# A change to a kernel

A Trainium2 kernel in raw Bass. Each change is traced through the code before it is run; then its result is given, and at the end why.

## The inputs

From the reference program:

~~~python
kernel_name = 'mk_xattn_ffn_d4_seqx_r4_7d67ff'
~~~

The reference program's inputs, by name, type and shape:

~~~text
x: float32 [8, 256, 256]
ctx_1024: float32 [8, 256, 256]
mask_BxS2_bk0: bool [8, 256]
L0_xattn_rms_scale: float32 [256]
L0_xattn_q_w: float32 [4, 256, 64]
L0_xattn_kv_w: float32 [2, 1, 256, 64]
L0_xattn_out_w: float32 [4, 64, 256]
L0_ffn_Wg: float32 [256, 8]
L0_ffn_W1: float32 [8, 256, 512]
L0_ffn_b1: float32 [8, 512]
L0_ffn_W2: float32 [8, 512, 256]
L0_ffn_b2: float32 [8, 256]
L1_xattn_Wq: float32 [256, 256]
L1_xattn_bq: float32 [256]
L1_xattn_Wk: float32 [256, 256]
L1_xattn_bk: float32 [256]
L1_xattn_Wv: float32 [256, 256]
L1_xattn_bv: float32 [256]
L1_xattn_Wo: float32 [256, 256]
L1_xattn_bo: float32 [256]
L1_ffn_gate_W: float32 [256, 8]
L1_ffn_gate_b: float32 [8]
L1_ffn_W1: float32 [8, 256, 512]
L1_ffn_b1: float32 [8, 512]
L1_ffn_W2: float32 [8, 512, 256]
L1_ffn_b2: float32 [8, 256]
L1_ffn_ln_gamma: float32 [256]
L1_ffn_ln_beta: float32 [256]
L2_xattn_ig_kernel: float32 [768, 4]
L2_xattn_ig_bias: float32 [4]
L2_xattn_fg_kernel: float32 [768, 4]
L2_xattn_fg_bias: float32 [4]
L2_xattn_outnorm_weight: float32 [4, 64]
L2_ffn_W_r: float32 [256, 256]
L2_ffn_W_k: float32 [256, 256]
L2_ffn_W_v: float32 [256, 256]
L2_ffn_mu_r: float32 [256]
L2_ffn_mu_k: float32 [256]
L3_xattn_Wq: float32 [256, 256]
L3_xattn_bq: float32 [256]
L3_xattn_Wk: float32 [256, 256]
L3_xattn_bk: float32 [256]
L3_xattn_Wv: float32 [256, 256]
L3_xattn_bv: float32 [256]
L3_xattn_Wo: float32 [256, 256]
L3_xattn_bo: float32 [256]
L3_ffn_router_w: float32 [8, 256]
L3_ffn_router_b: float32 [8]
L3_ffn_W: float32 [8, 256, 512]
L3_ffn_V: float32 [8, 256, 512]
L3_ffn_W_out: float32 [8, 512, 256]
~~~

## The kernel

This version passes the check below. Parts that the changes do not touch are left out, as marked.

~~~python
from contextlib import ExitStack
import numpy as np
import concourse.bass as bass
from concourse import mybir
F32 = mybir.dt.float32
BF16 = mybir.dt.bfloat16
I32 = mybir.dt.int32
U32 = mybir.dt.uint32
U8 = mybir.dt.uint8
ALU = mybir.AluOpType
ACT = mybir.ActivationFunctionType
AX = mybir.AxisListType
P = 128
B, S, D = 8, 256, 256
TPB = S // P
NT = B * TPB
# ... lines 17 to 20 left out
R = 128
# ... lines 22 to 25 left out
for _name, _width in (("ident", P), ("before", P), ("ones", P), ("upto", P), ("restart", P), ("head", 8),
                      ("iota", 8), ("even", 1), ("odd", 1), ("even8", 1), ("odd8", 1), ("pick", 4 * P), ("region", 8), ("token", NT), ("pads", 3), ("half", 16), ("cosq", S), ("sinq", S), ("cosk", S), ("sink", S)):
# ... lines 28 to 30 left out
PRIMED = 1
MINUS_ONES = float(np.array([0xBF80BF80], np.uint32).view(np.float32)[0])
def prime(eng, *sems):
    for sem in sems:
        eng.sem_inc(sem, PRIMED)
# ... lines 36 to 41 left out
    def sem(n):
        made.append(nc.alloc_semaphore(name + n))
        return made[-1]
    return sem
class Chain:
    def __init__(self, eng, sem, base=0):
        self.eng, self.sem, self.base, self.n = eng, sem, base, 0
    def __call__(self, ins):
        self.n += 1
        ins.then_inc(self.sem, 1)
        self.eng.wait_ge(self.sem, self.base + self.n)
# ... lines 53 to 65 left out
def over_batches(eng, front, pair, pairs, finish):
# ... lines 67 to 76 left out
    with eng.Fori(0, B // 2 - 1) as two:
# ... lines 78 to 84 left out
def after(eng, sem, count):
    if count > 0:
        eng.wait_ge(sem, count)
def mha_block(nc, G, layer, ctx_t):
# ... lines 89 to 99 left out
    with ExitStack() as ctx:
        sb = lambda n, shape, dt=F32: ctx.enter_context(nc.sbuf_tensor(name + n, shape, dt))
        sem = semaphores(nc, ctx, name)
# ... lines 103 to 110 left out
        pieces_dram = nc.dram_tensor(name + "pieces_dram", (2, 3, D, S), BF16, kind="Internal").ap()
# ... lines 112 to 143 left out
        def _(sync):
# ... lines 145 to 153 left out
            def lay(b, i):
                after(sync, t_done, HEADS * (b - RING + 1))
                sync.wait_ge(written[i], 16 * (b + 1))
                rows = pieces_dram[i].rearrange("j (e h) s -> (j e) h s", h=HEADS)
                at = 0
                for first, count in (((j, 1) for j in STACK_Q) if i == 0 else ((0, 3), (0, 2), (0, 1))):
                    sync.dma_start(stack[at:at + count * DH, b % RING, i, :, :],
                                   rows[first * DH:(first + count) * DH]).then_inc(stack_landed[b % RING], 16)
                    at += count * DH
            def lay_top(half):
                b, hf = divmod(half, 2)
                sync.wait_ge(top_ready, half + 1)
                for j in range(3):
                    sync.dma_start(stack[ROWS + j:ROWS + j + 1, b % RING, 0, 8 * hf:8 * hf + 8, :].rearrange("o h s -> o (h s)"),
                                   top_pieces[:, half % 2, j, :]).then_inc(top_landed[hf], 16)
            def front(b, half):
# ... lines 170 to 172 left out
                if half is not None:
                    lay_top(half)
# ... lines 175 to 186 left out
        def _(pool):
# ... lines 188 to 199 left out
            def top_pieces_of(half):
                pool.wait_ge(maxT_ready, half + 1)
                after(pool, top_landed[half % 2], 48 * (half // 2))
                source, piece = top[:, half % 2, :], lambda j: top_pieces[:, half % 2, j, :]
# ... lines 204 to 207 left out
                pool.wait_ge(top_ready, half + 1)
            def front(b, half):
                if b < B:
                    pieces_of(b, 1, kT, k_ready)
                if half is not None:
                    top_pieces_of(half)
# ... lines 214 to 223 left out
        def _(act):
# ... lines 225 to 244 left out
            def maxima_turned(half):
                act.wait_ge(maxT_done, half + 1)
                after(act, top_ready, half - 1)
                act.copy(top[:, half % 2, :], ps_x[0:HEADS, 0:P]).then_inc(maxT_ready, 1)
# ... lines 249 to 289 left out
        def _(vector):
            if G.moments_made:
                vector.sem_inc(var_ready, 1)
# ... lines 293 to 359 left out
        def _(pe):
# ... lines 361 to 406 left out
            def turn_maxima(half):
                pe.wait_ge(max_ready, 8 * (half + 1))
                b, hf = divmod(half, 2)
                if hf:
                    pe.wait_ge(xnT_ready, min(b + 3, B))
                    pe.wait_ge(maxT_ready, half)
                else:
                    pe.wait_ge(xnT_ready, 2)
                    after(pe, encT_ready, b - 1)
                    after(pe, maxT_ready, half)
                pe.transpose(ps_x[0:HEADS, 0:P], nmax[:, half % 2, :, :].rearrange("p h k -> p (h k)"), ident).then_inc(maxT_done, 1)
# ... lines 418 to 521 left out
SPARE = E * REGION
TOKENS = B * S
ROW = D + 16
TOK, TO = D, D + 1
class Dispatch:
    def __init__(self, nc, G, ctx, name, layer, joint, capacity, turned_in, logits_in, counts_in):
        sb = lambda n, shape, dt=F32: ctx.enter_context(nc.sbuf_tensor(name + n, shape, dt))
        sem = semaphores(nc, ctx, name)
        self.G, self.joint, self.capacity = G, joint, capacity
# ... lines 531 to 559 left out
    def begin(self, vector):
# ... lines 561 to 563 left out
        self.chain(vector, vector.tensor_copy(self.src[:, :, TOK], self.G.const("token")))
# ... lines 565 to 585 left out
        to = self.turned_in[b % len(self.turned_in)]
# ... lines 587 to 601 left out
        at, n = {"rank": (0, TPB * self.W * E), "total": (64, self.W * E)}[part]
        return self.counts_in[:, at:at + n]
    def route(self, pe, b):
        to = self.small(b, "logits")
# ... lines 606 to 635 left out
        before, ones = self.G.const("before"), self.G.const("ones")
# ... lines 637 to 650 left out
                                                ALU.add))
        self.chain(vector, vector.tensor_tensor(flat(self.running[:, :, :]), flat(self.running[:, :, :]),
                                                self.small(b, "total"), ALU.add))
        rank = self.rank[:, :, :, :]
        if self.joint:
            rank = rank.to_broadcast([P, TPB, 2, E])
        self.chain(vector, vector.tensor_tensor(self.picked[:, :, :, :], self.chosen[:, q, :, 0:2, :], rank, ALU.mult))
        self.chain(vector, vector.tensor_reduce(self.slot[:, pair, :], self.picked[:, :, :, :], AX.X, ALU.add))
        from_ = self.expert[:, pair, 0:1] if self.joint else self.slot[:, pair, 1:2]
        vector.tensor_copy(self.src[:, pair, TO:TO + 1], from_)
        vector.tensor_copy(self.slots[:, pair, :], self.slot[:, pair, :]).then_inc(self.placed, 1)
    def scatter(self, pool, b):
        pool.wait_ge(self.placed, b + 1)
        for t in (TPB * b, TPB * b + 1):
            for k in range(2 if self.joint else 1):
                pool.indirect_dma_start(self.G.rows[0][:, :], bass.IndirectOffsetOnAxis(self.slots[:, t, k:k + 1], 0),
                                        self.src[:, t, :], None).then_inc(self.scattered, 16)
    @property
    def all_scattered(self):
        return 16 * NT * (2 if self.joint else 1)
    def bound(self, vector):
        chain = lambda ins: self.chain(vector, ins)
        region = self.G.const("region").unsqueeze(1).to_broadcast([P, self.W, E])
        tiles, first = self.tiles[:, :, :], self.first[:, :, :]
        chain(vector.tensor_tensor(tiles, self.running[:, :, :], region, ALU.subtract))
        if self.capacity:
            chain(vector.tensor_scalar(tiles, tiles, float(self.capacity), None, ALU.min))
        chain(vector.tensor_scalar(tiles, tiles, float(R - 1), 1.0 / R, ALU.add, ALU.mult))
        chain(vector.tensor_scalar(self.tiles_i[:, :, :], tiles, -0.498, None, ALU.add))
        chain(vector.tensor_scalar(tiles, self.tiles_i[:, :, :], 1.0, None, ALU.max))
        for k in range(self.W):
            ins = vector.tensor_tensor_scan(self.first[:, k, :], self.G.const("ones")[:, 0:E], self.tiles[:, k, :], 0.0,
                                            ALU.mult, ALU.add)
        chain(ins)
        vector.tensor_copy(self.bounds[:, :, 0, :], first)
        vector.tensor_copy(self.bounds[:, :, 2, :], self.running[:, :, :])
        chain(vector.tensor_tensor(first, first, tiles, ALU.subtract))
        chain(vector.scalar_tensor_tensor(out=tiles, in0=region, scalar=1.0 / R, in1=first, op0=ALU.mult, op1=ALU.subtract))
        vector.tensor_copy(self.bounds[:, :, 1, :], tiles).then_inc(self.bounds_ready, 1)
    def pad(self, eng, n, pads):
        for e in range(E):
            at = eng.value_load(self.bounds[0:1, n, 2, e:e + 1], min_val=0, max_val=SPARE - R)
            eng.dma_start(self.G.rows[n][bass.ds(at, R), :], pads[:, :]).then_inc(self.padded, 16)
class Pass:
    def __init__(self, sem, p):
        s = lambda n: sem(f"{n}{p}_")
        self.x_landed, self.xT_done, self.xT_ready = s("x_landed"), s("xT_done"), s("xT_ready")
        self.h_done, self.hT_ready = s("h_done"), [s("hT0_ready"), s("hT1_ready")]
        self.gate_ready, self.gated = s("gate_ready"), s("gated")
        self.y_done, self.y_ready, self.stored = s("y_done"), s("y_ready"), s("stored")
        self.meta_landed, self.meta_free = s("meta_landed"), s("meta_free")
        self.away_s = s("away")
        self.boosted, self.sent = s("boosted"), s("sent")
def moe_block(nc, G, name, layer, weights, biases, capacity=None, over_all=True, affine=None, out_rows=None):
    GLU, BOOST = biases is None, affine is not None
    UP = len(weights) - 1
    WB = 3
    HALVES = ((0, 1), (2, 3))
    X, PS = G.X, G.PS
    with ExitStack() as ctx:
        sb = lambda m, shape, dt=F32: ctx.enter_context(nc.sbuf_tensor(name + m, shape, dt))
        sem = semaphores(nc, ctx, name)
        rt = Dispatch(nc, G, ctx, name + "r_", layer, not BOOST, capacity, [PS[0], PS[1]], [PS[2], PS[3]], PS[4])
        up = [[sb(f"up{q}{i}", [P, DC, H]) for i in range(UP)] for q in range(WB)]
        down = [sb(f"down{q}", [P, HC, D]) for q in range(WB)]
        b1, b2 = sb("b1", [P, E, HC]), sb("b2", [P, E, D])
        xt, xT = sb("xt", [P, D]), sb("xT", [P, DC, R])
        hT, gate = sb("hT", [P, HC, R]), sb("gate", [P, HC, R])
        y, meta, row2 = sb("y", [P, D]), sb("meta", [P, ROW]), sb("row2", [P, ROW])
        away, to = sb("away", [P, 1]), sb("to", [P, 2], U32)
        weight, total = sb("weight", [P, NT, 8]), sb("total", [P, NT])
        share, kept = sb("share", [P, 2, NT]), sb("kept", [P, NT, 2])
        took = [sb("took0", [P, NT, D]), sb("took1", [P, NT, D])]
        gamma_beta = sb("gamma_beta", [P, 2, D])
        z_stats, z_moments = sb("z_stats", [P, NT, 6]), sb("z_moments", [P, NT, 2])
        z_var, z_rstd = sb("z_var", [P, NT]), sb("z_rstd", [P, NT])
        biases_landed, affine_landed = sem("biases_landed"), sem("affine_landed")
        weights_landed = [sem(f"weights{q}_landed") for q in range(WB)]
        shifted, weight_ready, share_s = sem("shifted"), sem("weight_ready"), sem("shares")
        row2_ready = sem("row2_ready")
        took_landed = [sem(f"took{b}_landed") for b in range(B)]
        added, stats_done = [sem("first_added"), sem("both_added")], sem("stats_done")
        z_ready, z_root, scaled, x_moved, out_stored = sem("z_ready"), sem("z_root"), sem("scaled"), sem("x_moved"), sem("out_stored")
        summed, went_on = sem("summed"), sem("went_on")
        ps_t, ps_y, ps_h = PS[4], PS[5], [PS[6], PS[7]]
        passes = [Pass(sem, p) for p in range(2 if BOOST else 1)]
        pads = [G.pads[1], G.pads[0]] if BOOST else [G.pads[0]]
        block = ctx.enter_context(nc.Block())
        def each_expert(eng, p, body):
            ends = [eng.value_load(rt.bounds[0:1, p, 0, e:e + 1], min_val=0, max_val=TILES) for e in range(E)]
            for e in range(E):
                body(e, ends[e - 1] if e else 0, ends[e])
            return ends[-1]
        def rows_of(eng, p, e):
            base = eng.value_load(rt.bounds[0:1, p, 1, e:e + 1], min_val=0, max_val=E * CAP_TILES)
            return lambda j: G.rows[p][bass.ds(((j + base).with_bounds(min_val=0, max_val=E * CAP_TILES - 1)) * R, R), :]
        def gain(pool, b):
            pair = slice(TPB * b, TPB * (b + 1))
            pool.wait_ge(scaled, b + 1)
            x = X[:, pair, :]
            pool.tensor_tensor(took[0][:, pair, :], took[0][:, pair, :],
                               gamma_beta[:, 0, :].unsqueeze(1).to_broadcast([P, TPB, D]), ALU.mult).then_inc(x_moved, 1)
            pool.wait_ge(x_moved, b + 1)
            pool.tensor_tensor(x, x, took[0][:, pair, :], ALU.add)
        def combine(vector):
            for step in range(NT + 3):
                for behind, k in ((0, 0), (1, 1)):
                    t = step - behind
                    if not 0 <= t < NT:
                        continue
                    if k == 0:
                        vector.wait_ge(took_landed[t // TPB], 32)
                    else:
                        vector.wait_ge(added[0], t + 1)
                    vector.scalar_tensor_tensor(out=X[:, t, :], in0=took[k][:, t, :], scalar=share[:, k, t:t + 1],
                                                in1=X[:, t, :], op0=ALU.mult, op1=ALU.add).then_inc(added[k], 1)
                if out_rows is None:
                    moments_step(vector, X, G.stats, G.moments, step, added[1], stats_done)
            if out_rows is None:
                vector.wait_ge(stats_done, 2 * NT)
                vector.tensor_scalar(G.var_eps[:, :], G.moments[:, :, 1], LN_EPS, None, ALU.add)
                G.moments_made = True
        def fuse(vector):
            z = lambda t: rt.src[:, t, 0:D]
            vector.wait_ge(affine_landed, 16)
            def finish(b):
                pair = slice(TPB * b, TPB * (b + 1))
                vector.wait_ge(z_root, b + 1)
                for t in (TPB * b, TPB * b + 1):
                    ins = vector.tensor_scalar(took[0][:, t, :], z(t), z_moments[:, t, 0:1], z_rstd[:, t:t + 1],
                                               ALU.subtract, ALU.mult)
                ins.then_inc(scaled, 1)
            for b in range(B):
                pair = slice(TPB * b, TPB * (b + 1))
                vector.wait_ge(took_landed[b], 32)
                for k in range(2):
                    for t in (TPB * b, TPB * b + 1):
                        ins = vector.scalar_tensor_tensor(out=z(t), in0=took[k][:, t, :], scalar=share[:, k, t:t + 1],
                                                          in1=z(t), op0=ALU.mult, op1=ALU.add)
                    ins.then_inc(added[k], 1)
                    vector.wait_ge(added[k], b + 1)
                for t in (TPB * b, TPB * b + 1):
                    ins = vector.bn_stats(z_stats[:, t, :], z(t))
                ins.then_inc(stats_done, 1)
                x = X[:, pair, :]
                vector.tensor_tensor(x, x, gamma_beta[:, 1, :].unsqueeze(1).to_broadcast([P, TPB, D]), ALU.add).then_inc(summed, 1)
                vector.wait_ge(stats_done, 2 * b + 1)
                for t in (TPB * b, TPB * b + 1):
                    ins = vector.bn_aggr(z_moments[:, t, :], z_stats[:, t, :])
                ins.then_inc(stats_done, 1)
                vector.wait_ge(stats_done, 2 * b + 2)
                vector.wait_ge(summed, b + 1)
                vector.tensor_scalar(z_var[:, pair], z_moments[:, pair, 1], LN_EPS, None, ALU.add).then_inc(z_ready, 1)
                if b:
                    finish(b - 1)
            finish(B - 1)
        @block.sync
        def _(sync):
            if biases is not None:
                sync.dma_start(b1[:, :, :].rearrange("p e c -> p (e c)"), biases[0]).then_inc(biases_landed, 16)
                sync.dma_start(b2[:, :, :].rearrange("p e d -> p (e d)"), biases[1]).then_inc(biases_landed, 16)
            if BOOST:
                sync.dma_start(gamma_beta[:, :, :].rearrange("p i d -> p (i d)"), affine).then_inc(affine_landed, 16)
            sync.wait_ge(rt.bounds_ready, 1)
            for p in range(len(passes)):
                rt.pad(sync, p, pads[p])
            sync.wait_ge(rt.scattered, rt.all_scattered)
            sync.wait_ge(rt.padded, 16 * E * len(passes))
            for p, at in enumerate(passes):
                prime(sync, at.x_landed)
                if p:
                    sync.wait_ge(passes[0].sent, 16 + 16 * count)
                    sync.sem_inc(went_on, 1)
                def tiles(e, lo, hi):
                    rows = rows_of(sync, p, e)
# ... lines 826 to 831 stand in the diff
                sync.wait_ge(at.stored, 16 + 16 * count)
            for b in range(B):
                for k in range(2):
                    half = 1 - k if BOOST else k
                    sync.dma_start(took[k][:, TPB * b:TPB * (b + 1), :],
                                   G.yout[half * TOKENS + b * S:half * TOKENS + (b + 1) * S, :].rearrange("(t p) d -> p t d", p=P)
                                   ).then_inc(took_landed[b], 16)
            if out_rows is not None:
                for b in range(B):
                    pair = slice(TPB * b, TPB * (b + 1))
                    sync.wait_ge(added[1], TPB * (b + 1))
                    sync.dma_start(out_rows[:, pair, :], X[:, pair, :]).then_inc(out_stored, 16)
                sync.wait_ge(out_stored, 16 * B)
            sync.wait_ge(passes[-1].x_landed, PRIMED + 16 * count + 16)
            sync.sem_inc(went_on, 1)
        @block.gpsimd
        def _(pool):
            for p, at in enumerate(passes):
                pool.dma_start(G.yout[2 * TOKENS + p * R:2 * TOKENS + (p + 1) * R, :], pads[0][:, 0:D]).then_inc(at.stored, 16)
                if BOOST and p == 0:
                    pool.dma_start(G.rows[1][SPARE:SPARE + R, :], pads[0][:, :]).then_inc(at.sent, 16)
            for step in range(B + 3):
                if step < B:
                    rt.root(pool, step)
                if step >= 3:
                    rt.scatter(pool, step - 3)
            for p, at in enumerate(passes):
                prime(pool, at.meta_free, at.away_s)
# ... lines 860 to 866 stand in the diff
                            pool.tensor_copy(to[:, :], meta[:, TOK:TOK + 2]).then_inc(at.meta_free, 1)
                        elif BOOST:
                            pool.sem_inc(went_on, 1)
                            pool.tensor_copy(to[:, 0:1], meta[:, TOK:TOK + 1]).then_inc(at.meta_free, 1)
                        else:
                            pool.sem_inc(went_on, 1)
                            pool.tensor_scalar(away[:, :], meta[:, TO:TO + 1], float(e), -float(TOKENS), ALU.is_equal,
                                               ALU.mult).then_inc(at.away_s, 1)
                            pool.wait_ge(at.away_s, PRIMED + j + 1)
                            pool.sem_inc(went_on, 1)
                            pool.tensor_scalar(to[:, 0:1], away[:, :], meta[:, TOK:TOK + 1], None, ALU.add).then_inc(at.meta_free, 1)
                        pool.wait_ge(at.meta_free, PRIMED + j + 1)
                        pool.wait_ge(at.y_ready, PRIMED + j + 1)
                        pool.sem_inc(went_on, 1)
                        pool.indirect_dma_start(G.yout[:, :], bass.IndirectOffsetOnAxis(to[:, 0:1], 0),
                                                y[:, :], None).then_inc(at.stored, 16)
                        if BOOST and p == 0:
                            pool.wait_ge(at.boosted, PRIMED + j + 1)
                            pool.sem_inc(went_on, 1)
                            pool.indirect_dma_start(G.rows[1][:, :], bass.IndirectOffsetOnAxis(to[:, 1:2], 0),
                                                    row2[:, :], None).then_inc(at.sent, 16)
                pool.wait_ge(rt.bounds_ready, 1)
                each_expert(pool, p, tiles)
            if BOOST:
                pool.wait_ge(affine_landed, 16)
                for b in range(B):
                    pair = slice(TPB * b, TPB * (b + 1))
                    pool.wait_ge(z_ready, b + 1)
                    pool.tensor_tensor(z_rstd[:, pair], z_var[:, pair], G.mhalf(TPB), ALU.pow).then_inc(z_root, 1)
                    if b:
                        gain(pool, b - 1)
                gain(pool, B - 1)
        @block.scalar
        def _(act):
            def load(n):
                q, e = n % WB, n % E
                for i in reversed(range(UP)):
                    act.dma_start(up[q][i][:, :, :], weights[i][e].rearrange("(c p) n -> p c n", p=P)).then_inc(weights_landed[q], 16)
                act.dma_start(down[q][:, :, :], weights[UP][e].rearrange("(c p) n -> p c n", p=P)).then_inc(weights_landed[q], 16)
            for n in range(WB - 1):
                load(n)
            for b in range(B):
                rt.turned(act, b)
            act.wait_ge(shifted, 1)
            act.activation(weight[:, :, :], weight[:, :, :], ACT.Exp).then_inc(weight_ready, 1)
            if not GLU:
                act.wait_ge(biases_landed, 32)
            act.wait_ge(rt.bounds_ready, 1)
            act.wait_ge(rt.scattered, rt.all_scattered)
            act.wait_ge(rt.padded, 16 * E * len(passes))
            for p, at in enumerate(passes):
                prime(act, at.gate_ready)
                if not GLU:
                    prime(act, at.hT_ready[0])
                if p:
                    act.wait_ge(passes[0].sent, 16 + 16 * count)
                    act.sem_inc(went_on, 1)
                def expert(e, lo, hi):
                    n = E * p + e
                    if n + WB - 1 < E * len(passes):
                        if e:
                            act.wait_ge(at.y_done, PRIMED + lo)
                        elif p:
                            act.wait_ge(passes[0].y_done, PRIMED + count)
# ... lines 931 to 942 stand in the diff
                            act.activation(gate[:, :, :].rearrange("p c r -> p (c r)"), ps_h[1][:, :],
                                           ACT.Sigmoid).then_inc(at.gate_ready, 1)
                        else:
                            for m in HALVES[0]:
# ... lines 947 to 952 stand in the diff
            rt.begin(vector)
            if BOOST:
                vector.memset(row2[:, D:ROW], 0.0).then_inc(row2_ready, 1)
                vector.wait_ge(row2_ready, 1)
            for step in range(B + 3):
                if step < B:
                    rt.moments_of(vector, step)
                if 1 <= step <= B:
                    rt.normalize(vector, step - 1)
                if 2 <= step <= B + 1:
                    rt.choose(vector, step - 2)
                if step >= 3:
                    rt.place(vector, step - 3)
            rt.bound(vector)
            shares = Chain(vector, share_s)
            vector.tensor_tensor(weight[:, :, :], rt.best[:, :, :], rt.best[:, :, 0:1].to_broadcast([P, NT, 8]),
                                 ALU.subtract).then_inc(shifted, 1)
            if capacity:
                shares(vector.scalar_tensor_tensor(out=kept[:, :, :], in0=rt.expert[:, :, :], scalar=-float(REGION),
                                                   in1=rt.slot[:, :, :], op0=ALU.mult, op1=ALU.add))
                shares(vector.tensor_scalar(kept[:, :, :], kept[:, :, :], float(capacity), None, ALU.is_lt))
            vector.wait_ge(weight_ready, 1)
            shares(vector.tensor_reduce(total[:, :], weight[:, :, :] if over_all else weight[:, :, 0:2], AX.X, ALU.add))
            shares(vector.reciprocal(total[:, :], total[:, :]))
            for k in range(2):
                ins = vector.tensor_tensor(share[:, k, :], weight[:, :, k], total[:, :], ALU.mult)
            shares(ins)
            if capacity:
                for k in range(2):
                    ins = vector.tensor_tensor(share[:, k, :], share[:, k, :], kept[:, :, k], ALU.mult)
                shares(ins)
            if not GLU:
                vector.wait_ge(biases_landed, 32)
            for p, at in enumerate(passes):
                prime(vector, at.xT_ready, at.hT_ready[1], at.y_ready, at.gated, at.boosted)
                if GLU:
                    prime(vector, at.hT_ready[0])
                def xT_of(j):
                    vector.wait_ge(at.xT_done, PRIMED + j + 1)
                    vector.wait_ge(at.h_done, PRIMED + 2 * j)
                    vector.tensor_copy(xT[:, :, :].rearrange("p c r -> p (c r)"), ps_t[:, 0:D]).then_inc(at.xT_ready, 1)
                xT_of(0)
                def expert(e, lo, hi):
                    with vector.Fori(lo, hi) as j:
                        if GLU:
                            flat = lambda a: a[:, :, :].rearrange("p c r -> p (c r)")
                            vector.wait_ge(at.gate_ready, PRIMED + j + 1)
                            vector.wait_ge(at.y_done, PRIMED + j)
                            vector.tensor_tensor(flat(hT), ps_h[1][:, :], flat(gate), ALU.mult).then_inc(at.gated, 1)
                            vector.wait_ge(at.gated, PRIMED + j + 1)
                            vector.wait_ge(at.h_done, PRIMED + 2 * j + 2)
                            for i, (m, _) in enumerate(HALVES):
                                part = flat(hT)[:, m * R:(m + 2) * R]
                                vector.tensor_tensor(part, ps_h[0][:, m * R:(m + 2) * R], part, ALU.mult).then_inc(at.hT_ready[i], 1)
                        else:
                            vector.wait_ge(at.h_done, PRIMED + 2 * j + 2)
                            for m in HALVES[1]:
                                ins = vector.tensor_scalar(hT[:, m, :], ps_h[1][:, (m - 2) * R:(m - 1) * R],
                                                           b1[:, e, m:m + 1], 0.0, ALU.add, ALU.max)
                            ins.then_inc(at.hT_ready[1], 1)
                        xT_of(j + 1)
                        vector.wait_ge(at.y_done, PRIMED + j + 1)
                        vector.wait_ge(at.stored, 16 + 16 * j)
                        if GLU:
                            vector.tensor_copy(y[:, :], ps_y[:, 0:D]).then_inc(at.y_ready, 1)
                        else:
                            vector.tensor_tensor(y[:, :], ps_y[:, 0:D], b2[:, e, :], ALU.add).then_inc(at.y_ready, 1)
                        if BOOST and p == 0:
                            vector.wait_ge(at.meta_landed, 16 * j + 16)
                            vector.wait_ge(at.sent, 16 + 16 * j)
                            vector.tensor_scalar(row2[:, TOK:TOK + 1], meta[:, TOK:TOK + 1], -float(TOKENS), None, ALU.add)
                            vector.wait_ge(at.y_ready, PRIMED + j + 1)
                            vector.scalar_tensor_tensor(out=row2[:, 0:D], in0=y[:, :], scalar=0.5, in1=meta[:, 0:D],
                                                        op0=ALU.mult, op1=ALU.add).then_inc(at.boosted, 1)
                each_expert(vector, p, expert)
            if BOOST:
                fuse(vector)
            else:
                combine(vector)
        @block.tensor
        def _(pe):
# ... lines 1034 to 1042 left out
            for p, at in enumerate(passes):
# ... lines 1044 to 1051 left out
                def expert(e, lo, hi):
# ... lines 1053 to 1055 left out
                    with pe.Fori(lo, hi) as j:
# ... lines 1057 to 1067 left out
                        for i, half in enumerate(HALVES):
                            pe.wait_ge(at.hT_ready[i], PRIMED + j + 1)
                            for m in half:
# ... lines 1071 to 1082 left out
def l0_attention(nc, G, a):
# ... lines 1084 to 1089 left out
    with ExitStack() as ctx:
        sb = lambda n, shape, dt=F32: ctx.enter_context(nc.sbuf_tensor(name + n, shape, dt))
        sem = semaphores(nc, ctx, name)
# ... lines 1093 to 1125 left out
        def _(pool):
            step = Chain(pool, root_s)
            half = G.mhalf(NT)
            pool.wait_ge(var_ready, 1)
            step(pool.tensor_tensor(rstd[:, :], var_eps[:, :], half, ALU.pow))
# ... lines 1131 to 1133 left out
            step(pool.tensor_tensor(xf[:, :], xf[:, :], half, ALU.pow))
            pool.tensor_tensor(xf[:, :], xf[:, :], rstd[:, :], ALU.mult).then_inc(root_ready, 1)
            pool.wait_ge(c_sq_ready, 1)
            pool.tensor_tensor(cf[:, :], c_sq[:, :], half, ALU.pow).then_inc(root_ready, 1)
# ... lines 1138 to 1165 left out
        def _(vector):
# ... lines 1167 to 1206 left out
            def rotate_k(b, q):
# ... lines 1208 to 1214 left out
                for i, rows in enumerate(("even", "odd")):
                    ins = vector.tensor_scalar(kTm[:, i, :], kT[:, :], G.const(rows), None, ALU.mult)
# ... lines 1217 to 1354 left out
def l2_attention(nc, G, a):
# ... lines 1356 to 1362 left out
    with ExitStack() as ctx:
        sb = lambda n, shape, dt=F32: ctx.enter_context(nc.sbuf_tensor(name + n, shape, dt))
        sem = semaphores(nc, ctx, name)
# ... lines 1366 to 1402 left out
        def _(pool):
# ... lines 1404 to 1414 left out
            def keys(b, q):
                if not isinstance(b, int) or b >= 2:
                    pool.wait_ge(qk_done, PRIMED + HEADS * (b - 1))
                for i, rows in enumerate(("even8", "odd8")):
                    ins = pool.tensor_tensor(kTm[:, q, i, :, :].rearrange("p c s -> p (c s)"),
                                             ctxT[:, bass.ds(b, 1), :, :].rearrange("p o c s -> p (o c s)"),
                                             G.const(rows).to_broadcast([P, DC * S]), ALU.mult)
# ... lines 1422 to 1433 left out
            def root_of(b, q):
                pool.wait_ge(var2_ready, PRIMED + b + 1)
                pool.tensor_tensor(root[:, :], root[:, :], G.const("half")[:, 0:TPB * HEADS], ALU.pow).then_inc(root_ready, 1)
# ... lines 1437 to 1467 left out
        def _(vector):
# ... lines 1469 to 1558 left out
            def variance(b, q):
# ... lines 1560 to 1563 left out
                vector.sem_inc(chain_s, 1)
# ... lines 1565 to 1569 left out
        def _(pe):
# ... lines 1571 to 1597 left out
            for i, rows in enumerate((ig, z)):
                for t in range(NT):
                    at = (NT * i + t) * HEADS
                    ins = pe.transpose(ps_c[:, at:at + HEADS], flat(rows[:, :, :])[:, t * P:(t + 1) * P],
# ... lines 1602 to 1646 left out
def one_ahead(eng, body):
    body(0, 0, True)
    with eng.Fori(0, B // 2 - 1) as two:
# ... lines 1650 to 1656 left out
        sem = semaphores(nc, ctx, name)
# ... lines 1658 to 1782 left out
class Shared:
# ... lines 1784 to 1788 left out
    def mhalf(self, n):
        return self.const("half")[:, 0:n]
# ... lines 1791 to 1797 left out
def build(nc, a, out):
    x_rows = a["x"].rearrange("b (k p) d -> p (b k) d", p=P)
    out_rows = out.rearrange("b (k p) d -> p (b k) d", p=P)
    with ExitStack() as ctx:
# ... lines 1802 to 1805 left out
        stored = ctx.enter_context(nc.semaphore("stored"))
        G = Shared(X, consts, PS)
        G.moments_made = False
        G.stats = ctx.enter_context(nc.sbuf_tensor("x_stats", [P, NT, 6], F32))
        G.moments = ctx.enter_context(nc.sbuf_tensor("x_moments", [P, NT, 2], F32))
        G.var_eps = ctx.enter_context(nc.sbuf_tensor("x_var_eps", [P, NT], F32))
        G.mask = ctx.enter_context(nc.sbuf_tensor("mask", [P, B, S], U8))
        G.mask_landed = ctx.enter_context(nc.semaphore("mask_landed"))
        G.context = ctx.enter_context(nc.sbuf_tensor("context", [P, NT, D], F32))
        G.context_landed = ctx.enter_context(nc.semaphore("context_landed"))
        G.weights, G.landed = {}, {}
# ... lines 1817 to 1820 left out
        G.out_rows, G.out_written = out_rows, False
        G.rows = [nc.dram_tensor(f"rows{i}", (SPARE + R, ROW), F32, kind="Internal").ap() for i in range(2)]
        G.yout = nc.dram_tensor("yout", (2 * TOKENS + 2 * R, D), F32, kind="Internal").ap()
        G.pads = [ctx.enter_context(nc.sbuf_tensor(f"pad{i}", [P, ROW], F32)) for i in range(2)]
        zeroed = ctx.enter_context(nc.semaphore("zeroed"))
        with nc.Block() as block:
            @block.vector
            def _(vector):
# ... lines 1829 to 1833 left out
                vector.tensor_copy(G.pads[0][:, TOK:TOK + 2], consts[:, lo:lo + 2])
                vector.tensor_copy(G.pads[1][:, TOK:TOK + 1], consts[:, lo:lo + 1])
                vector.tensor_copy(G.pads[1][:, TO:TO + 1], consts[:, lo + 2:lo + 3])
            def keep(eng, layer):
                for n, shape in KEPT[layer]:
# ... lines 1839 to 1845 left out
                    eng.dma_start(to, source).then_inc(G.landed[layer], 16)
# ... lines 1847 to 1859 left out
        with nc.Block() as block:
            @block.sync
            def _(sync):
                if not G.out_written:
                    sync.dma_start(out_rows, X[:, :, :]).then_inc(stored, 16)
                    sync.wait_ge(stored, 16)
# ... lines 1866 to 1879 left out
def constants():
# ... lines 1881 to 1890 left out
    put("token", TOKENS + P * np.arange(NT)[None, :] + p)
    put("pads", np.concatenate([2 * TOKENS + p, np.full((P, 1), -1), SPARE + p], axis=1))
# ... lines 1893 to 1895 left out
    put("half", -0.5)
# ... lines 1897 to 1905 left out
    for q, at in (("q", S), ("k", 0)):
# ... lines 1907 to 1911 left out
def kernel(**inputs):
# ... lines 1913 to 1916 left out
    rows = lambda a: np.broadcast_to(a.reshape(1, -1), (P, a.size))
# ... lines 1918 to 1922 left out
    for n in "13":
        part = lambda m: by_feature(i[f"L{n}_xattn_{m}"]) if m[1] in "qk" else i[f"L{n}_xattn_{m}"]
        laid["w_mha" + n] = np.stack([T(part("W" + m)) for m in "qkvo"])
        laid["v_mha" + n] = cat(chunks(part("bq")), chunks(part("bk")), rows(part("bv")), rows(part("bo")))
    hidden_chunks = lambda a: np.ascontiguousarray(a.reshape(E * HC, P).T)
    laid["w_route0"], laid["b_route0"] = i["L0_ffn_Wg"], np.zeros((P, E), np.float32)
    laid["w_route1"], laid["b_route1"] = i["L1_ffn_gate_W"], rows(i["L1_ffn_gate_b"])
    laid["w_route3"], laid["b_route3"] = T(i["L3_ffn_router_w"]), rows(i["L3_ffn_router_b"])
    for n in "01":
        laid["W1_" + n], laid["W2_" + n] = i[f"L{n}_ffn_W1"], i[f"L{n}_ffn_W2"]
        laid["b1_" + n], laid["b2_" + n] = hidden_chunks(i[f"L{n}_ffn_b1"]), rows(i[f"L{n}_ffn_b2"])
    laid["W_3"], laid["V_3"], laid["Wout_3"] = i["L3_ffn_W"], i["L3_ffn_V"], i["L3_ffn_W_out"]
    laid["affine1"] = cat(rows(i["L1_ffn_ln_gamma"]), rows(i["L1_ffn_ln_beta"]))
# ... lines 1936 to 1948 left out
    laid["out_gain_2"] = rows(i["L2_xattn_outnorm_weight"])
# ... lines 1950 to 1960 left out
~~~

## The check

Each version is built for the chip and then run in the instruction-level simulator with its race detector on. The run must end, and the outputs must be finite and agree with the reference within bounds. A version can fail by a data race, a semaphore race, a deadlock, NaN or inf, wrong values, a read of memory that it has not written, or a refusal by the build. The simulator fills memory that was never written with NaN and refuses most reads of bytes that still belong to an earlier tile.

## Change 1, to the kernel above

~~~diff
--- before.py
+++ after.py
@@ -826,6 +826,9 @@
                     with sync.Fori(lo, hi) as j:
                         sync.wait_ge(at.xT_done, PRIMED + j)
                         sync.dma_start(xt[:, :], rows(j)[:, 0:D]).then_inc(at.x_landed, 16)
+                        if not (BOOST and p == 0):
+                            sync.wait_ge(at.meta_free, PRIMED + j)
+                            sync.dma_start(meta[:, TOK:TOK + 2], rows(j)[:, TOK:TOK + 2]).then_inc(at.meta_landed, 16)
                 count = each_expert(sync, p, tiles)
                 sync.wait_ge(at.xT_done, PRIMED + count)
                 sync.dma_start(xt[:, :], G.rows[p][0:R, 0:D]).then_inc(at.x_landed, 16)
@@ -860,7 +863,6 @@
                 def tiles(e, lo, hi):
                     with pool.Fori(lo, hi) as j:
                         pool.wait_ge(at.meta_landed, 16 * j + 16)
-                        pool.wait_ge(at.stored, 16 + 16 * j)
                         if BOOST and p == 0:
                             pool.wait_ge(at.sent, 16 + 16 * j)
                             pool.sem_inc(went_on, 1)
@@ -931,12 +933,6 @@
                         load(n + WB - 1)
                     rows = rows_of(act, p, e)
                     with act.Fori(lo, hi) as j:
-                        act.wait_ge(at.meta_free, PRIMED + j)
-                        if BOOST and p == 0:
-                            act.wait_ge(at.boosted, PRIMED + j)
-                            act.dma_start(meta[:, :], rows(j)).then_inc(at.meta_landed, 16)
-                        else:
-                            act.dma_start(meta[:, TOK:TOK + 2], rows(j)[:, TOK:TOK + 2]).then_inc(at.meta_landed, 16)
                         act.wait_ge(at.h_done, PRIMED + 2 * j + 1)
                         if GLU:
                             act.wait_ge(at.gated, PRIMED + j)
@@ -947,6 +943,10 @@
                                 ins = act.activation(hT[:, m, :], ps_h[0][:, m * R:(m + 1) * R], ACT.Relu,
                                                      bias=b1[:, e, m:m + 1])
                             ins.then_inc(at.hT_ready[0], 1)
+                        if BOOST and p == 0:
+                            act.wait_ge(at.meta_free, PRIMED + j)
+                            act.wait_ge(at.boosted, PRIMED + j)
+                            act.dma_start(meta[:, :], rows(j)).then_inc(at.meta_landed, 16)
                 count = each_expert(act, p, expert)
         @block.vector
         def _(vector):
~~~

### Trace

1. Hunks in order.
 - Sync, tile loop: outside BOOST pass 0, a `meta_free` wait and a DMA into `meta[:, TOK:TOK + 2]`, counted on `at.meta_landed`.
 - Pool, tile loop: `pool.wait_ge(at.stored, 16 + 16 * j)` goes; it stood before the writes of `to`/`away`.
 - Act, loop top: both meta DMAs and their `meta_free`/`boosted` waits go.
 - Act, loop end: the BOOST pass 0 full-row DMA and its two waits come back after the activations.

2. Sync's DMA writes `meta`; pool reads it. For j=0 the wait is `meta_free` 1, met by pool's prime. For j=5 it is 6, met when pool's tile-4 read finished, since `then_inc(at.meta_free, 1)` sits on the last reader. In the non-BOOST arm the `away` read is earlier and is waited through `away_s`. One DMA at a time is in flight on `meta_landed`: tile j's is issued only after pool saw 16j and read. Each pass has its own semaphore and one issuing engine. Closed.

3. Is the DRAM source ready on sync? Before the loops sync waits `rt.scattered`, `rt.padded` and `bounds_ready`; for p=1 it also waits `passes[0].sent` at 16 + 16·count. `rows(j)` serves both DMAs with the same bounds.

4. Pass 1 reuses `meta`. The last pass-0 readers are pool's `to` copy and vector's `boosted` step; the final `sent` DMA is issued after pool waits on both `meta_free` and `boosted`, and sync waits on `sent`. Ordered.

5. Can sync stall the pipeline for ever? At iteration j it has already issued x(j), then needs pool's read of tile j-1. Pool gets there after `y_ready` of tile j-2. Vector runs `xT_of(j-1)` before that y, needing x(j-1), issued in sync's previous iteration ahead of its meta wait. With j=1: y is not needed before pool's tile-0 read. No cycle; the trailing x load follows the loop.

6. Act, BOOST pass 0: iteration j waits `h_done`, writes hT, then waits `boosted` 1+j, that is vector's tile j-1, whose meta act issued one iteration before. Vector's tile j then waits `meta_landed` 16j+16 after y, and y depends on hT, already written. `stored` for y(j) is tile j-1's, which pool issued from meta(j-1). No cycle. The expert-boundary load waits only for earlier y.

7. Did the moved waits guard hT? Formerly `boosted` j implied `y_done` of tile j-1 before act's relu. Now only `h_done` 1+2j+1 stands there. The printed PE tile iteration ends with the matmuls consuming hT, and the Trainium skill's TensorE page says matmuls complete in program order, so an `h_done` from the next iteration follows them. The h-issuing lines are left out. Act's write in the non-BOOST arm relied on `h_done` alone too, where `meta_free` says nothing of y. That fits h being issued inside the iteration.

8. Does the removed `stored` wait leave two `stored` DMAs open? The indirect DMA j waits `y_ready` 2+j; vector raises it after `stored` 16+16j. For j=0 this covers the pad DMA, for j=3 DMA 2. So DMA order, `y`, repeated spare rows of `yout` and the semaphore counts stay ordered.

9. What of `to`? Pool writes it for tile j after `meta_landed`, and tile j-1's indirect DMA may still be moving data; in BOOST pass 0 `sent` is waited, otherwise nothing names its completion. Is the offset read still open? The Trainium skill's DMA page has GpSimd's Q7 cores generate the descriptors, so offsets are consumed on the issuing engine, ahead of the later Pool write. The skill does not say at which moment the offsets are released, nor how the detector books them.

10. Evidence before the change: pass 1's first `to` write waited on pass 1's own `stored` and on act's meta, which waited `passes[0].sent`. The completion of pass 0's last `stored` DMA was not named there, yet its offsets came from `to[:, 0:1]`. That version passes, which suggests offsets are taken at issue, though queue order credited through `sent` could also explain it. After the change that point is ordered by sync's `stored` wait.

11. Operands: 4-byte elements, HWDGE, plain copy without cast; no new storage. Legal.

12. Weighing: meta, hT, `stored` and both loops close. The riskiest access is the `to` rewrite under a live indirect DMA, closed only by issue-time offset use on Pool. A pass is the forecast, with a data race as the alternative.

Verdict before the run: it passes the check (chance of passing: 62 in 100).

### Result

The version failed with a data race.

~~~text
RaceCondition: Single-core race (core 0)
WRITE(f0_to) without proper synchronization with prior op READ(f0_to) that updates f0_stored0_ to 32, but this WRITE only waited on f0_stored0_ >= 16.
Prior Instruction I-2046 :  PL DMACopy out=[dt.float32@yout_set:[[256, 4352], [1, 256]]] in=[dt.float32@f0_y_set:[[256, 128], [1, 256]], dt.uint32@f0_to_set:[[2, 128], [1, 1]], R[Pool_last_index_2044]] queue=qPoolDynamic mode=Copy oob_is_err=True cce_op=AluOpType.bypass single_packet=False ant_dge_precooked=False  update:S[f0_stored0_]+=16
Current Instruction I-2040 :  PL TensorScalarPtr out=[dt.uint32@f0_to_set:[[2, 128], [1, 1]]] in=[dt.float32@f0_away_set:[[1, 128], [1, 1]], dt.float32@f0_meta_set+256:[[272, 128], [1, 1]]] op0=AluOpType.add reverse0=False op1=AluOpType.bypass reverse1=False apply_transpose=False is_tensor_scalar_addr=False is_scalar_tensor_tensor=False is_tensor_tensor_scan=False negate_second_output=False  update:S[f0_meta_free0_]++1
~~~

## Trying a fix

Step 9 names this hazard. `f0_stored0_` at 32 is tile 0's indirect DMA after the pad; the `f0_to` write is tile 1's, knowing only 16. The deleted pool `stored` wait must return; ahead of the branch it covers all three arms' rewrites of `to`.

~~~diff
--- before.py
+++ after.py
@@ -864,4 +864,5 @@
                     with pool.Fori(lo, hi) as j:
                         pool.wait_ge(at.meta_landed, 16 * j + 16)
+                        pool.wait_ge(at.stored, 16 + 16 * j)
                         if BOOST and p == 0:
                             pool.wait_ge(at.sent, 16 + 16 * j)
~~~

Tile 1 again waits for 32 before writing `to`, and tile j for 16 + 16j, so, with the `sent` wait in BOOST pass 0, the previous offset reads are complete in every arm. Pool issued that earlier DMA before this wait, so no cycle arises with sync's meta load. Both moved meta loads stay. The remaining risk is a hidden fault in them, chiefly act's `hT` write in BOOST pass 0 without the earlier `boosted` wait, whose PE ordering rests on left-out lines. Chance of passing: 84 in 100.

The patched version passed the check.

The pass confirms that the one restored wait orders the rewrites of `to`, and that the moved meta loads hold under the check; the patched version was not run on a chip. It cures the fault but takes back the change's deletion in pool. In the non-BOOST arm it also holds back the `away` computation, which need not wait for `stored`; there the wait could stand after `pool.wait_ge(at.away_s, PRIMED + j + 1)`.

## Why change 1 failed

The deciding rule comes from the message: an indirect DMA's offsets still count as being read after it is issued, so a rewrite of them must be ordered after that read. A wait on the DMA's own increment does this, directly or through another engine. Before the change, the pool wait ahead of the branch did that for each tile after the first of a pass.

Whether a chip would be harmed is unclear. The Trainium skill's DMA page has Q7 cores generate the descriptors, and its GPSIMD page warns that consecutive Pool instructions are no barrier between cores. In the non-BOOST arm the `away_s` wait stands in between, which helps only if offsets are consumed as descriptors are generated. BOOST pass 1 has no such wait.

The trace in hindsight. Steps 9 and 10 went wrong. Step 9 asked the right question, with "nothing names its completion", then assumed that "offsets are consumed on the issuing engine, ahead of the later Pool write". Knowing who generates the descriptors gives no time at which `to` is free.

Step 10 let the passing kernel's start of pass 1 stand for the rule, while conceding that `sent` could explain it. A wait on `sent`, which a later DMA of the same queue raises, can order the earlier offset read without any release at issue. That place proves nothing about a later tile of one pass, where the deleted line was the explicit guard.

Step 8 holds for `y`, but its vector wait comes too late for `to`, which is written earlier in the tile. Running j=1 gives 32 required against 16 known. Step 12 named the access and the data race as the alternative, then ranked it second.

To carry over. When a wait on an indirect DMA's completion is removed, check the next write of its offset tile as well as of its data tile: the issue of the DMA does not release the offsets, so the write needs a wait, its own or one reached through another engine, or an explicit drain on GpSimd, that comes after their read.
